# A change to a kernel

A Trainium2 kernel in raw Bass. Each change is traced through the code before it is run; then its result is given, and at the end why.

## The inputs

From the reference program:

~~~python
kernel_name = 'mk_vit_tower_postln_d2_tok_img256_r4_fbe535'
~~~

The reference program's inputs, by name, type and shape:

~~~text
x: float32 [4, 64, 56, 56]
L0_tok_W1: float32 [576, 64]
L0_tok_b1: float32 [64]
L0_tok_W2: float32 [64, 576]
L0_tok_b2: float32 [576]
L0_tok_W3: float32 [576, 64]
L0_tok_b3: float32 [64]
L0_attn_norm1_g: float32 [64]
L0_attn_norm1_b: float32 [64]
L0_attn_conv_w: float32 [64, 1, 3]
L0_attn_conv_b: float32 [64]
L0_attn_in_proj_w: float32 [256, 64]
L0_attn_ssm_conv_w: float32 [128, 1, 4]
L0_attn_ssm_conv_b: float32 [128]
L0_attn_x_proj_w: float32 [68, 128]
L0_attn_dt_proj_w: float32 [128, 4]
L0_attn_dt_proj_b: float32 [128]
L0_attn_A_log: float32 [128, 32]
L0_attn_Dp: float32 [128]
L0_attn_out_proj_w: float32 [64, 128]
L0_attn_norm2_g: float32 [64]
L0_attn_norm2_b: float32 [64]
L0_attn_mlp_w1: float32 [256, 64]
L0_attn_mlp_b1: float32 [256]
L0_attn_mlp_w2: float32 [64, 256]
L0_attn_mlp_b2: float32 [64]
L0_ffn_W1: float32 [64, 256]
L0_ffn_b1: float32 [256]
L0_ffn_Wg: float32 [256, 8]
L0_ffn_bg: float32 [8]
L0_ffn_Wd: float32 [8, 256, 64]
L0_ffn_bd: float32 [8, 64]
L1_attn_W_qkv: float32 [64, 192]
L1_attn_b_qkv: float32 [192]
L1_ffn_attention_mask: float32 [8, 1, 1, 1024]
L1_ffn_wr: float32 [64, 1]
L1_ffn_br: float32 [1]
L1_ffn_w1: float32 [64, 256]
L1_ffn_b1: float32 [256]
L1_ffn_w2: float32 [256, 64]
L1_ffn_b2: float32 [64]
~~~

## The kernel

This version passes the check below. Parts that the changes do not touch are left out, as marked.

~~~python
from contextlib import ExitStack
import concourse.bass as bass
import numpy as np
from concourse import mybir
ALU = mybir.AluOpType
ACT = mybir.ActivationFunctionType
F32 = mybir.dt.float32
BF16 = mybir.dt.bfloat16
U32 = mybir.dt.uint32
AX_X = mybir.AxisListType.X
B, C, IMG = 4, 64, 56
L = IMG * IMG
T = B * L
ROWS = 8
CH = ROWS * IMG
NJ = L // CH
PW = IMG + 2
E, N_STATE, DT_RANK = 128, 32, 4
HID = 256
N_EXP = 8
HEADS, HD = 8, 8
EPS = 1e-5
LEAD = 2
# ... lines 24 to 28 left out
    def __init__(self, sem, lead=LEAD):
        self.sem, self.lead = sem, lead
    def start(self, eng):
        eng.sem_inc(self.sem, self.lead)
    def wait(self, eng, n):
        eng.wait_ge(self.sem, n + (1 + self.lead))
    def wait_free(self, eng, n, depth=None):
        eng.wait_ge(self.sem, n + (1 + self.lead - (depth or self.lead)))
def flow(eng, count, per, lag):
    for u in range(per):
        yield lambda d, u=u: (0, u - d) if u >= d else None
    with eng.Fori(1, count) as k:
        for u in range(per):
            yield lambda d, u=u: (k, u - d) if u >= d else (k - 1, u - d + per)
    for u in range(lag):
        yield lambda d, u=u: (count - 1, u - d + per) if u < d else None
class Order:
    def __init__(self, eng, sem, per_iteration):
        self.eng, self.sem, self.per = eng, sem, per_iteration
    def at(self, iteration):
        self.base, self.k = iteration * self.per, 0
    def __call__(self, ins):
        ins.then_inc(self.sem, 1)
        self.k += 1
        assert self.k <= self.per
        self.eng.wait_ge(self.sem, self.base + self.k)
class Place:
    def __init__(self, nc, stage, ctx, sems):
        self.nc, self.stage, self.ctx, self.sems = nc, stage, ctx, sems
    def sb(self, name, shape, dt=F32):
        return self.ctx.enter_context(self.nc.sbuf_tensor(f"sb_{self.stage}_{name}", shape, dt))
    def bank(self, name, dt=F32):
        return self.ctx.enter_context(self.nc.psum_tensor(f"{self.stage}_{name}", [128, 512], dt))
    def sem(self, name):
        self.sems.append(self.nc.alloc_semaphore(name=f"{self.stage}_{name}"))
        return self.sems[-1]
    def done(self, name, lead=LEAD):
        return Done(self.sem(name), lead)
def pad_image(nc, sems, A):
    with ExitStack() as ctx:
        m = Place(nc, "pad", ctx, sems)
        img = m.sb("img", [128, 2, PW, PW])
        zeroed, loaded, stored = m.sem("zeroed"), m.sem("loaded"), m.sem("stored")
        block = ctx.enter_context(nc.Block())
# ... lines 73 to 76 left out
        def _(sp):
            sp.wait_ge(zeroed, 1)
            for h in range(2):
                for s in range(2):
                    sp.dma_start(img[C * s:C * s + C, h, 1:1 + IMG, 1:1 + IMG],
                                 A["x"][2 * h + s]).then_inc(loaded, 16)
            sp.wait_ge(loaded, 64)
            for h in range(2):
                sp.dma_start(A["xpad"][2 * h:2 * h + 2].rearrange("b c n -> (b c) n"),
# ... lines 86 to 114 stand in the diff
        def _(sp):
# ... lines 116 to 221 stand in the diff
    with ExitStack() as ctx:
        m = Place(nc, name, ctx, sems)
        center, mean = m.sb("center", [128, 128]), m.sb("mean", [128, 128])
        eps, gb, zero = m.sb("eps", [128, 1]), m.sb("gb", [128, 2]), m.sb("zero", [C, 2])
        x, sq, y, ln, rstd, nrm = (m.sb(n, [128, UNITS, NCH]) for n in ("x", "sq", "y", "ln", "rstd", "nrm"))
        ps_cen = [m.bank(f"ps_cen{u}") for u in range(UNITS)]
        ps_var = [m.bank(f"ps_var{u}") for u in range(UNITS)]
        w_in, ready, padded = m.sem("w_in"), m.sem("ready"), m.sem("padded")
        x_in = [m.sem(f"x_in{u}") for u in range(UNITS)]
        y_out = [m.sem(f"y_out{u}") for u in range(UNITS)]
        cen_mm, var_mm, squares, lns = (m.done(n, UNITS) for n in ("cen_mm", "var_mm", "squares", "lns"))
        wr, br, w_row = m.sb("wr", [128, 128]), m.sb("br", [2, 1]), m.sb("w_row", [2, UNITS, NCH])
        w_mm, w_read = m.done("w_mm", UNITS), m.done("w_read", UNITS)
        w_out = [m.sem(f"w_out{u}") for u in range(UNITS)] if router else None
        rstds, nrms, y_done = (m.done(n, UNITS) for n in ("rstds", "nrms", "y_done"))
        block = ctx.enter_context(nc.Block())
        n_w = 3 + (0 if affine is None else 4) + (2 if router else 0)
        span = L + 2 * pad
        ITER = L // NCH // 2
# ... lines 241 to 244 left out
        def columns(k, u, s, width, first):
            return bass.ds(k * (2 * NCH) + (u // 2 * NCH + (2 * s + u % 2) * width + first), NCH)
        @block.sync
        def _(sp):
# ... lines 249 to 258 left out
            for k, u in units(sp):
                cen_mm.wait_free(sp, k * UNITS + u)
                for s in range(2):
                    sp.dma_start(x[C * s:C * s + C, u, :], A[src][:, columns(k, u, s, L, 0)]).then_inc(x_in[u], 16)
        @block.tensor
        def _(pe):
# ... lines 265 to 268 left out
            for item in flow(pe, ITER, UNITS, 3 if router else 1):
# ... lines 270 to 285 left out
        def _(act):
# ... lines 287 to 290 left out
            for item in flow(act, ITER, UNITS, 2):
# ... lines 292 to 296 left out
                if item(1):
# ... lines 298 to 300 left out
                    act.activation(ln[:, v, :], ps_var[v][:, 0:NCH], ACT.Ln, bias=eps[:]).then_inc(lns.sem, 1)
# ... lines 302 to 359 left out
U_ROW, B_ROW, C_ROW, SZ_ROW, DTP_ROW = range(5)
def in_projection(nc, sems, A):
    with ExitStack() as ctx:
# ... lines 363 to 376 left out
        w_in = m.sem("w_in")
# ... lines 378 to 381 left out
        bcr_mm, bc_done, dtr_done, dt_mm, dt_done = (m.done(n, B) for n in ("bcr_mm", "bc_done", "dtr_done",
                                                                            "dt_mm", "dt_done"))
        dve_steps, dve_steps2, cleared = m.sem("dve_steps"), m.sem("dve_steps2"), m.sem("cleared")
# ... lines 385 to 388 left out
        NW = 16 * len(weights)
# ... lines 390 to 466 left out
        def _(act):
# ... lines 468 to 471 left out
            for item in flow(act, NJ, B, 2):
# ... lines 473 to 487 left out
                if item(2):
# ... lines 489 to 491 left out
                    act.activation(res[:, b, DTP_ROW, :], ps_d[:, 0:CH], ACT.Identity,
                                   bias=dt_b[:]).then_inc(dt_done.sem, 1)
# ... lines 494 to 501 left out
def step_sizes(nc, sems, A):
    with ExitStack() as ctx:
        m = Place(nc, "dts", ctx, sems)
        NU = 4
        x, u = m.sb("x", [E, NU, CH]), m.sb("u", [E, NU, CH])
        e, w, lw = m.sb("e", [E, NU, CH]), m.sb("w", [E, NU, CH]), m.sb("lw", [E, NU, CH])
        lost, ln, top = m.sb("lost", [E, CH]), m.sb("ln", [E, CH]), m.sb("top", [E, NU, CH])
# ... lines 509 to 526 left out
        def _(act):
# ... lines 528 to 530 left out
            order = Order(act, act_steps, 1)
            for item in flow(act, ITER, NU, 3):
                if item(0):
# ... lines 534 to 537 left out
                    order(act.activation(e[:, i, :], x[:, i, :], ACT.Abs))
                    act.activation(e[:, i, :], e[:, i, :], ACT.Exp, scale=-1.0).then_inc(e_done.sem, 1)
# ... lines 540 to 543 left out
                if item(2):
# ... lines 545 to 547 left out
                    act.activation(parts[:, v, :, 0, :], val[:, v, :, :], ACT.Copy).then_inc(firsts.sem, 1)
                if item(3):
                    k, v = item(3)
                    rests.wait(act, k * NU + v)
                    act.activation(parts[:, v, :, 1, :], rest[:, v, :, :], ACT.Copy).then_inc(seconds.sem, 1)
        @block.vector
        def _(dve):
            for d in (w_done, vals, rests, all_done):
                d.start(dve)
            order, order2 = Order(dve, dve_steps, 2), Order(dve, dve_steps2, 2)
            for item in flow(dve, ITER, NU, 3):
                if item(0):
                    k, i = item(0)
                    order.at(k * NU + i)
                    e_done.wait(dve, k * NU + i)
                    l_done.wait_free(dve, k * NU + i)
                    dve.tensor_scalar(w[:, i, :], e[:, i, :], 1.0, None, ALU.add).then_inc(w_done.sem, 1)
                    w_done.wait(dve, k * NU + i)
                    order(dve.scalar_tensor_tensor(lost[:], w[:, i, :], -1.0, e[:, i, :], ALU.add, ALU.subtract))
                    order(dve.scalar_tensor_tensor(top[:, i, :], x[:, i, :], 0.0, lost[:], ALU.max, ALU.subtract))
                if item(1):
                    k, v = item(1)
                    order2.at(k * NU + v)
                    l_done.wait(dve, k * NU + v)
                    all_done.wait_free(dve, k * NU + v)
                    order2(dve.scalar_tensor_tensor(ln[:], w[:, v, :], 1.0, lw[:, v, :], ALU.is_gt, ALU.mult))
                    order2(dve.tensor_tensor(val[:, v, 0, :], top[:, v, :], ln[:], ALU.add))
# ... lines 575 to 583 left out
                    dve.tensor_tensor(parts[:, v, :, 2, :], rest[:, v, :, :], parts[:, v, :, 1, :],
                                      ALU.subtract).then_inc(all_done.sem, 1)
        @block.gpsimd
        def _(pool):
            with pool.Fori(0, ITER) as k:
                for i in range(NU):
                    all_done.wait(pool, k * NU + i)
                    pool.dma_start(A["dt_parts"][:, :, :, bass.ds(k * (NU * CH) + i * CH, CH)].rearrange("e v i t -> e (v i) t"),
# ... lines 592 to 601 stand in the diff
        sel = m.sb("sel", [96, 8, 128], BF16)
        ysel = m.sb("ysel", [128, 8, 32])
        a_neg, dp = m.sb("a_neg", [128, G]), m.sb("dp", [E, 1])
# ... lines 605 to 626 stand in the diff
                sp.dma_start(t[:], A[a]).then_inc(w_in, 16)
            with sp.Fori(0, NJ) as j:
                for b in range(B):
                    p, n = b % 2, j * B + b
                    cols = bass.ds(j * CH + b * L, CH)
                    y_done.wait_free(sp, n)
                    for i in range(3):
                        for t, v in ((dtq, 0), (duq, 1)):
                            sp.dma_start(t[32 * i:32 * i + 32, p, :, :],
                                         A["dt_parts"][:, v, i, :].rearrange("(q r) t -> r q t", r=32)[:, :, cols]).then_inc(c_in[p], 16)
# ... lines 637 to 670 stand in the diff
            act.wait_ge(a_ready, 1)
            act.mul(a_neg[:], a_neg[:], -1.0).then_inc(a_ready, 1)
# ... lines 673 to 742 stand in the diff
    with ExitStack() as ctx:
        m = Place(nc, "outp", ctx, sems)
        w = m.sb("w", [E, C])
        yz, h0, h1 = m.sb("yz", [E, 2, CH]), m.sb("h0", [C, 2, CH]), m.sb("h1", [C, 2, CH])
        ps = [m.bank(f"ps{p}") for p in range(2)]
        w_in = m.sem("w_in")
        x_in = [m.sem(f"x_in{p}") for p in range(2)]
        out = [m.sem(f"out{p}") for p in range(2)]
        mm, added = m.done("mm"), m.done("added")
        block = ctx.enter_context(nc.Block())
        @block.sync
        def _(sp):
            sp.dma_start(w[:], A["out_proj_w"]).then_inc(w_in, 16)
            with sp.Fori(0, T // CH // 2) as k:
                for p in range(2):
                    added.wait_free(sp, k * 2 + p)
                    for t, a in ((yz, "yz"), (h0, "h0")):
                        sp.dma_start(t[:, p, :], A[a][:, bass.ds(k * (2 * CH) + p * CH, CH)]).then_inc(x_in[p], 16)
        @block.tensor
        def _(pe):
            mm.start(pe)
            pe.wait_ge(w_in, 16)
            with pe.Fori(0, T // CH // 2) as k:
                for p in range(2):
                    pe.wait_ge(x_in[p], k * 32 + 32)
                    added.wait_free(pe, k * 2 + p)
                    pe.matmul(ps[p][0:C, 0:CH], w[:], yz[:, p, :], start=True, stop=True).then_inc(mm.sem, 1)
        @block.vector
        def _(dve):
            added.start(dve)
            with dve.Fori(0, T // CH // 2) as k:
                for p in range(2):
                    dve.wait_ge(x_in[p], k * 32 + 32)
                    dve.wait_ge(out[p], k * 16)
                    mm.wait(dve, k * 2 + p)
                    dve.tensor_tensor(h1[:, p, :], ps[p][0:C, 0:CH], h0[:, p, :], ALU.add).then_inc(added.sem, 1)
        @block.gpsimd
        def _(pool):
            with pool.Fori(0, T // CH // 2) as k:
                for p in range(2):
                    added.wait(pool, k * 2 + p)
                    pool.dma_start(A["h1"][:, bass.ds(k * (2 * CH) + p * CH, CH)], h1[:, p, :]).then_inc(out[p], 16)
            for p in range(2):
                pool.wait_ge(out[p], 16 * (T // CH // 2))
def mlp(nc, sems, A, name, src, dst, weights, func, table, adds=(), gate=None):
    U = 4
    with ExitStack() as ctx:
        m = Place(nc, name, ctx, sems)
        w1, w2 = m.sb("w1", [128, HID]), m.sb("w2", [128, 2, 128])
        b1, b2 = m.sb("b1", [128, 2]), m.sb("b2", [C, 1])
# ... lines 793 to 796 left out
        y1, y2 = m.sb("y1", [C, U, CH]), m.sb("y2", [C, U, CH])
        ps_h = [[m.bank(f"ps_h{p}{i}") for i in range(2)] for p in range(2)]
        ps_y = [m.bank(f"ps_y{p}") for p in range(2)]
        ps_g = [m.bank(f"ps_g{p}") for p in range(2)]
        w_in, filled = m.sem("w_in"), m.sem("filled")
        x_in = [m.sem(f"x_in{u}") for u in range(U)]
        out = [m.sem(f"out{u}") for u in range(U)]
        hid_mm, hidden, y_mm, y_read, y_done = (m.done(n, U) for n in ("hid_mm", "hidden", "y_mm", "y_read", "y_done"))
        gate_mm, gates, steps = m.done("gate_mm", U), m.done("gates", U), m.sem("steps")
# ... lines 806 to 809 left out
        def _(sp):
            for t, a in ((w1, weights[0]), (b2, weights[3])):
                sp.dma_start(t[:], A[a]).then_inc(w_in, 16)
            for i in range(2):
                sp.dma_start(b1[:, i:i + 1], A[weights[1]][128 * i:128 * i + 128, :]).then_inc(w_in, 16)
                sp.dma_start(w2[:, i, :], A[weights[2]][128 * i:128 * i + 128, :]).then_inc(w_in, 16)
            with sp.Fori(0, K) as k:
                for u in range(U):
                    cols = bass.ds(k * (U * CH) + u * CH, CH)
                    y_done.wait_free(sp, k * U + u)
                    sp.dma_start(x[0:C, u, :], A[src][:, cols]).then_inc(x_in[u], 16)
# ... lines 821 to 825 left out
        def _(pe):
# ... lines 827 to 830 left out
            with pe.Fori(0, K) as k:
                for i in range(U + 1):
                    if i < U:
# ... lines 834 to 836 left out
                        for h in range(2):
                            mm = pe.matmul(ps_h[p][h][:, 0:CH], w1[:, 128 * h:128 * h + 128], x[:, i, :],
# ... lines 839 to 844 left out
                    if i >= 1:
# ... lines 846 to 848 left out
                        for h in range(2):
                            mm = pe.matmul(ps_y[p][:, 0:CH], w2[:, h, :], hid[:, p, h, :], start=h == 0, stop=h == 1)
# ... lines 851 to 907 left out
def experts(nc, sems, A):
    TT, NTT, U = 112, 4, 4
    with ExitStack() as ctx:
        m = Place(nc, "moe", ctx, sems)
        w1, b1 = m.sb("w1", [128, HID]), m.sb("b1", [128, 2])
# ... lines 913 to 925 left out
        ps_y = [m.bank(f"ps_y{i}") for i in range(3)]
        w_in, filled = m.sem("w_in"), m.sem("filled")
        x_in = [m.sem(f"x_in{u}") for u in range(U)]
        out = [m.sem(f"out{p}") for p in range(2)]
        hid_mm, hidden, logit_mm, shifted, exps = (m.done(n, U) for n in ("hid_mm", "hidden", "logit_mm",
                                                                          "shifted", "exps"))
        y_mm, y_read, wt_done, reduced = (m.done(n, 2 * NTT) for n in ("y_mm", "y_read", "wt_done", "reduced"))
        w_mm, w_copied, o_mm, t2_done = (m.done(n, U) for n in ("w_mm", "w_copied", "o_mm", "t2_done"))
        steps = m.sem("steps")
        block = ctx.enter_context(nc.Block())
        K = T // CH // U
        NW = 16 * 11
# ... lines 938 to 962 left out
            def hidden_layer(k, c):
                n = k * U + c
                pe.wait_ge(x_in[c], k * 16 + 16)
                hidden.wait_free(pe, n, 1)
                for i in range(2):
                    mm = pe.matmul(ps_h[i][:, 0:CH], w1[:, 128 * i:128 * i + 128], x[:, c, :],
                                   start=True, stop=True)
                mm.then_inc(hid_mm.sem, 1)
# ... lines 971 to 1117 left out
KT = 128
# ... lines 1119 to 1142 left out
        both, flag = m.sb("both", [1, 2]), m.sb("flag", [1, 1], I32)
        ps_peak = m.bank("ps_peak")
        v_filled = m.sem("v_filled")
        w_in, steps, filled, v_out = m.sem("w_in"), m.sem("steps"), m.sem("filled"), m.sem("v_out")
        x_in = [m.sem(f"x_in{p}") for p in range(2)]
        q_out, k_out = [m.sem(f"q_out{p}") for p in range(2)], [m.sem(f"k_out{p}") for p in range(2)]
        mm, read, split, v_mm, v_read = (m.done(n, 2 * NJ) for n in ("mm", "read", "split", "v_mm", "v_read"))
# ... lines 1150 to 1155 left out
        def store(eng, s, half, p, i, par, sem):
            for part in range(3):
                eng.dma_start(A["qk_rows"][s][bass.ds((half * 2 + p) * HEADS, HEADS), part, :, i * CH:i * CH + CH],
                              parts[C * s:C * s + C, par, part, :]).then_inc(sem[par], 16)
# ... lines 1160 to 1264 left out
        half = L // 2
# ... lines 1266 to 1285 left out
        self.NM, self.NT, self.NG = len(self.maxima), len(self.tiles), len(self.groups)
        self.first = [i == 0 or g[0] != self.groups[i - 1][0] for i, g in enumerate(self.groups)]
        self.last = self.first[1:] + [True]
        self.group_of = {i: g for g, (_, ids) in enumerate(self.groups) for i in ids}
    def order(self, attend=True, maxima=True):
        done, seen, joined_at = 0, 0, None
        for g in range(self.NG + 1 if attend else 0):
            ids = self.groups[g][1] if g < self.NG else []
            for k in range(0, len(ids), 2):
                yield "scores", ids[k:k + 2]
                seen += len(ids[k:k + 2])
                upto = min(self.NM, round(self.NM * seen / (0.93 * self.NT))) if maxima else 0
                for r in range(done, upto):
                    yield "maxima", r
                if maxima and done < self.NM <= upto:
                    yield "join", 0
                    joined_at = g
                done = upto
            if g >= 1:
                yield "weigh", g - 1
                if self.last[g - 1]:
                    yield "copy", g - 1
            if joined_at is not None and g - 1 == joined_at:
                yield "turn", 0
                joined_at = None
        if not attend:
            yield from (("maxima", r) for r in range(self.NM))
            yield "join", 0
            yield "turn", 0
# ... lines 1315 to 1319 left out
HALF = 64
def attention(nc, sems, A):
    half, n_heads = L // 2, B * HEADS
# ... lines 1323 to 1338 left out
        w_in, filled = m.sem("w_in"), m.sem("filled")
# ... lines 1340 to 1343 left out
        score_mm, exps, pv_mm = m.done("score_mm", 8), m.done("exps", 8), m.done("pv_mm", 8)
        max_mm, max_read = m.done("max_mm", 8), m.done("max_read", 8)
        joined, split, copied, steps = m.done("joined"), m.done("split"), m.done("copied"), m.sem("steps")
# ... lines 1347 to 1549 left out
    R, NR = 96, HEADS * 4 * (HD + 1) // 96
# ... lines 1551 to 1554 left out
        ln, rec, y, t3 = (m.sb(n, [C, B, CH]) for n in ("ln", "rec", "y", "t3"))
        ps = [m.bank(f"ps{b}") for b in range(B)]
        w_in = m.sem("w_in")
        x_in = [m.sem(f"x_in{b}") for b in range(B)]
        out = [m.sem(f"out{b}") for b in range(B)]
        mm, lns, recs, quots, added = (m.done(n, B) for n in ("mm", "lns", "recs", "quots", "added"))
# ... lines 1561 to 1621 left out
def pick_tokens(nc, sems, A):
    W = L // 32
# ... lines 1624 to 1626 left out
        group, before = m.sb("group", [128, 128]), m.sb("before", [128, 128])
# ... lines 1628 to 1632 left out
        zeros, upto = m.sb("zeros", [128, W]), m.sb("upto", [128, W])
        room, take, ws = m.sb("room", [128, 1]), m.sb("take", [128, W]), m.sb("ws", [128, W])
        ps, ps2 = m.bank("ps"), m.bank("ps2")
        w_in, counted, summed, steps, done, out = (m.sem("w_in"), m.sem("counted"), m.sem("summed"),
                                                   m.sem("steps"), m.sem("done"), m.sem("out"))
# ... lines 1638 to 1726 left out
    sel, ysel = np.zeros((96, 8, 128)), np.zeros((128, 8, 32))
# ... lines 1728 to 1759 left out
    A = {n: nc.dram_tensor(f"in_{n}", a.shape, mybir.dt.from_np(a.dtype), kind="ExternalInput").ap()
         for n, a in arrays.items()}
    A["out"] = nc.dram_tensor("out_0_dram", (C, T), F32, kind="ExternalOutput").ap()
    for n, shape in SCRATCH.items():
        A[n] = nc.dram_tensor(f"mid_{n}", shape, F32).ap()
# ... lines 1765 to 1814 left out
~~~

## The check

Each version is built for the chip and then run in the instruction-level simulator with its race detector on. The run must end, and the outputs must be finite and agree with the reference within bounds. A version can fail by a data race, a semaphore race, a deadlock, NaN or inf, wrong values, a read of memory that it has not written, or a refusal by the build. The simulator fills memory that was never written with NaN and refuses most reads of bytes that still belong to an earlier tile.

## Change 1, to the kernel above

~~~diff
--- before.py
+++ after.py
@@ -86,29 +86,32 @@
                              img[:, h, :, :].rearrange("p a b -> p (a b)")).then_inc(stored, 16)
             sp.wait_ge(stored, 32)
 def tokenize(nc, sems, A):
-    NT, RING = 5, 4
-    STEPS = B * NT
+    NT, RING, NPR = 5, 2, B // 2
+    STEPS = NPR * NT
     with ExitStack() as ctx:
         m = Place(nc, "tok", ctx, sems)
-        w1, w3 = m.sb("w1", [128, NT, C]), m.sb("w3", [128, NT, 128])
+        w1, w3 = m.sb("w1", [128, NT, C]), m.sb("w3", [128, NT, C])
         w2, b2 = m.sb("w2", [128, NT * 128]), m.sb("b2", [128, NT])
-        b1, b3 = m.sb("b1", [C, 1]), m.sb("b3", [C, 1])
+        b1, b3 = m.sb("b1", [128, 1]), m.sb("b3", [128, 1])
         left, right = m.sb("left", [128, B, 10 * PW]), m.sb("right", [128, B, 10 * PW])
         h1 = m.sb("h1", [128, 2, CH])
-        gate, gated = m.sb("gate", [128, RING, CH]), m.sb("gated", [128, RING, CH])
-        h0 = m.sb("h0", [C, B, CH])
+        gate, gated = m.sb("gate", [128, RING, 2, CH]), m.sb("gated", [128, NT, 2, CH])
+        h0 = m.sb("h0", [128, NPR, CH])
         psH = [m.bank(f"psH{i}") for i in range(2)]
-        psS = [m.bank(f"psS{i}") for i in range(RING)]
+        psS = [ctx.enter_context(nc.psum_tensor(f"tok_psS{i}", [128, 2, 512], F32)) for i in range(RING)]
         psO = [m.bank(f"psO{i}") for i in range(2)]
-        w_in, cleared = m.sem("w_in"), m.sem("cleared")
-        patches_in = [m.sem(f"patches_in{b}") for b in range(B)]
-        h0_out = [m.sem(f"h0_out{b}") for b in range(B)]
+        w_in, zeros = m.sem("w_in"), m.sem("zeros")
+        patches_in = [m.sem(f"patches_in{t}") for t in range(NPR)]
+        h0_out = [m.sem(f"h0_out{t}") for t in range(NPR)]
         hidden_mm, hidden, h0_done = m.done("hidden_mm"), m.done("hidden"), m.done("h0_done")
         score_mm, gates, prods, out_mm = (m.done(n, STEPS) for n in ("score_mm", "gates", "prods", "out_mm"))
         block = ctx.enter_context(nc.Block())
         rows = [128] * 4 + [64]
+        NW = 16 * 21
+        def window(k):
+            return (left, k * PW) if k < 3 else (right, 0 if k == 3 else 2 * PW)
         def patch(b, k):
-            src, off = (left, k * PW) if k < 3 else (right, 0 if k == 3 else 2 * PW)
+            src, off = window(k)
             v = src[0:rows[k], b, off:off + ROWS * PW]
             return v.rearrange("c (r w) -> c r w", w=PW)[:, :, 0:IMG]
         @block.sync
@@ -116,106 +119,116 @@
             for k in range(NT):
                 r = slice(128 * k, 128 * k + rows[k])
                 sp.dma_start(w1[0:rows[k], k, :], A["tok_W1"][r, :]).then_inc(w_in, 16)
-                sp.dma_start(w3[0:rows[k], k, :], A["tok_W3"][r, :]).then_inc(w_in, 16)
+                sp.dma_start(w3[0:rows[k], k, :], A["tok_W3"][r, 0:C]).then_inc(w_in, 16)
                 sp.dma_start(b2[0:rows[k], k:k + 1], A["tok_b2"][r, :]).then_inc(w_in, 16)
-            sp.dma_start(w2[:], A["tok_W2"]).then_inc(w_in, 16)
-            sp.dma_start(b1[:], A["tok_b1"]).then_inc(w_in, 16)
-            sp.dma_start(b3[:], A["tok_b3"]).then_inc(w_in, 16)
+            for s in range(2):
+                half = slice(C * s, C * s + C)
+                sp.dma_start(w2[half, :], A["tok_W2"][0:C, :]).then_inc(w_in, 16)
+                sp.dma_start(b1[half, :], A["tok_b1"]).then_inc(w_in, 16)
+                sp.dma_start(b3[half, :], A["tok_b3"]).then_inc(w_in, 16)
             with sp.Fori(0, NJ) as j:
-                for b in range(B):
-                    prods.wait_free(sp, j * STEPS + (b * NT + NT - 1))
+                for t in range(NPR):
+                    prods.wait_free(sp, j * STEPS + (t * NT + NT - 1))
                     base = j * (ROWS * PW)
-                    for tile, lo, off, ln in ((left, 0, 0, 580), (left, 64, 1, 579),
-                                              (right, 0, 2, 578), (right, 64, PW + 2, 520)):
-                        sp.dma_start(tile[lo:lo + 64, b, 0:ln],
-                                     A["xpad"][b][:, bass.ds(base + off, ln)]).then_inc(patches_in[b], 16)
+                    for b in (2 * t, 2 * t + 1):
+                        for tile, lo, off, ln in ((left, 0, 0, 580), (left, 64, 1, 579),
+                                                  (right, 0, 2, 578), (right, 64, PW + 2, 520)):
+                            sp.dma_start(tile[lo:lo + 64, b, 0:ln],
+                                         A["xpad"][b][:, bass.ds(base + off, ln)]).then_inc(patches_in[t], 16)
         @block.tensor
         def _(pe):
             for d in (hidden_mm, score_mm, out_mm):
                 d.start(pe)
-            pe.wait_ge(w_in, 16 * 18)
-            pe.wait_ge(cleared, 1)
-            def hidden_layer(j, b):
-                pe.wait_ge(patches_in[b], j * 64 + 64)
-                hidden.wait_free(pe, j * B + b)
+            pe.wait_ge(w_in, NW)
+            pe.wait_ge(zeros, 2)
+            def hidden_layer(j, t):
+                pe.wait_ge(patches_in[t], j * 128 + 128)
+                hidden.wait_free(pe, j * NPR + t)
                 for k in range(NT):
-                    mm = pe.matmul(psH[b % 2][0:C, 0:CH], w1[0:rows[k], k, :], patch(b, k),
-                                   start=k == 0, stop=k == NT - 1)
+                    for s in range(2):
+                        mm = pe.matmul(psH[t][C * s:C * s + C, 0:CH], w1[0:rows[k], k, :], patch(2 * t + s, k),
+                                       start=k == 0, stop=k == NT - 1, tile_position=(0, C * s))
                 mm.then_inc(hidden_mm.sem, 1)
             with pe.Fori(0, NJ) as j:
                 hidden_layer(j, 0)
                 for q in range(STEPS + 2):
                     if q < STEPS:
-                        b, k = divmod(q, NT)
+                        t, k = divmod(q, NT)
                         if k == 0:
-                            hidden.wait(pe, j * B + b)
+                            hidden.wait(pe, j * NPR + t)
                         gates.wait_free(pe, j * STEPS + q, RING)
-                        pe.matmul(psS[q % RING][:, 0:CH], w2[:, 128 * k:128 * k + 128], h1[:, b % 2, :],
-                                  start=True, stop=True).then_inc(score_mm.sem, 1)
-                        if k == 1 and b + 1 < B:
-                            hidden_layer(j, b + 1)
+                        for s in range(2):
+                            half = slice(C * s, C * s + C)
+                            mm = pe.matmul(psS[q % RING][:, s, 0:CH], w2[half, 128 * k:128 * k + 128], h1[half, t, :],
+                                           start=True, stop=True)
+                        mm.then_inc(score_mm.sem, 1)
+                        if k == 1 and t + 1 < NPR:
+                            hidden_layer(j, t + 1)
                     if q >= 2:
-                        b, k = divmod(q - 2, NT)
+                        t, k = divmod(q - 2, NT)
                         if k == 0:
-                            h0_done.wait_free(pe, j * B + b)
+                            h0_done.wait_free(pe, j * NPR + t)
                         prods.wait(pe, j * STEPS + (q - 2))
-                        pe.matmul(psO[b % 2][:, 0:CH], w3[0:rows[k], k, :], gated[0:rows[k], (q - 2) % RING, :],
-                                  start=k == 0, stop=k == NT - 1).then_inc(out_mm.sem, 1)
+                        for s in range(2):
+                            mm = pe.matmul(psO[t][C * s:C * s + C, 0:CH], w3[:, k, :], gated[:, k, s, :],
+                                           start=k == 0, stop=k == NT - 1, tile_position=(0, C * s))
+                        mm.then_inc(out_mm.sem, 1)
         @block.scalar
         def _(act):
             for d in (hidden, gates, h0_done):
                 d.start(act)
             act.preload_act_table_set("sigmoid_and_others")
-            act.wait_ge(w_in, 16 * 18)
-            act.wait_ge(cleared, 1)
-            def relu(j, b):
-                hidden_mm.wait(act, j * B + b)
-                if b >= 2:
-                    score_mm.wait(act, j * STEPS + ((b - 1) * NT - 1))
-                else:
-                    score_mm.wait_free(act, j * STEPS + ((b + 1) * NT - 1), 2 * NT)
-                act.activation(h1[0:C, b % 2, :], psH[b % 2][0:C, 0:CH], ACT.Relu, bias=b1[:]).then_inc(hidden.sem, 1)
-            def finish(j, b):
-                out_mm.wait(act, j * STEPS + (b * NT + NT - 1))
-                act.wait_ge(h0_out[b], j * 16)
-                act.activation(h0[:, b, :], psO[b % 2][0:C, 0:CH], ACT.Identity, bias=b3[:]).then_inc(h0_done.sem, 1)
+            act.wait_ge(w_in, NW)
+            def relu(j, t):
+                hidden_mm.wait(act, j * NPR + t)
+                score_mm.wait_free(act, j * STEPS + (t * NT + NT - 1), STEPS)
+                act.activation(h1[:, t, :], psH[t][:, 0:CH], ACT.Relu, bias=b1[:]).then_inc(hidden.sem, 1)
+            def finish(j, t):
+                out_mm.wait(act, j * STEPS + (t * NT + NT - 1))
+                act.wait_ge(h0_out[t], j * 32)
+                act.activation(h0[:, t, :], psO[t][:, 0:CH], ACT.Identity, bias=b3[:]).then_inc(h0_done.sem, 1)
             with act.Fori(0, NJ) as j:
                 relu(j, 0)
                 for q in range(STEPS):
-                    b, k = divmod(q, NT)
+                    t, k = divmod(q, NT)
                     r = rows[k]
                     score_mm.wait(act, j * STEPS + q)
                     prods.wait_free(act, j * STEPS + q, RING)
-                    act.activation(gate[0:r, q % RING, :], psS[q % RING][0:r, 0:CH], ACT.Sigmoid,
+                    act.activation(gate[0:r, q % RING, :, :], psS[q % RING][0:r, :, 0:CH], ACT.Sigmoid,
                                    bias=b2[0:r, k:k + 1]).then_inc(gates.sem, 1)
-                    if k == 2 and b + 1 < B:
-                        relu(j, b + 1)
-                    if k == 3 and b >= 1:
-                        finish(j, b - 1)
-                finish(j, B - 1)
+                    if k == 2 and t + 1 < NPR:
+                        relu(j, t + 1)
+                    if k == 3 and t >= 1:
+                        finish(j, t - 1)
+                finish(j, NPR - 1)
         @block.vector
         def _(dve):
             prods.start(dve)
-            dve.memset(h1[C:128, :, :], 0.0).then_inc(cleared, 1)
+            dve.memset(w3[64:128, NT - 1, :], 0.0).then_inc(zeros, 1)
+            dve.memset(gated[64:128, NT - 1, :, :], 0.0).then_inc(zeros, 1)
             with dve.Fori(0, NJ) as j:
                 for q in range(STEPS):
-                    b, k = divmod(q, NT)
+                    t, k = divmod(q, NT)
                     r = rows[k]
                     if k == 0:
-                        dve.wait_ge(patches_in[b], j * 64 + 64)
+                        dve.wait_ge(patches_in[t], j * 128 + 128)
                     gates.wait(dve, j * STEPS + q)
-                    out_mm.wait_free(dve, j * STEPS + q, RING)
-                    dve.tensor_tensor(gated[0:r, q % RING, :].rearrange("c (r w) -> c r w", w=IMG), patch(b, k),
-                                      gate[0:r, q % RING, :].rearrange("c (r w) -> c r w", w=IMG),
-                                      ALU.mult).then_inc(prods.sem, 1)
+                    out_mm.wait_free(dve, j * STEPS + q, NT)
+                    for s in range(2):
+                        mult = dve.tensor_tensor(gated[0:r, k, s, :].rearrange("c (r w) -> c r w", w=IMG),
+                                                 patch(2 * t + s, k),
+                                                 gate[0:r, q % RING, s, :].rearrange("c (r w) -> c r w", w=IMG), ALU.mult)
+                    mult.then_inc(prods.sem, 1)
         @block.gpsimd
         def _(pool):
             with pool.Fori(0, NJ) as j:
-                for b in range(B):
-                    h0_done.wait(pool, j * B + b)
-                    pool.dma_start(A["h0"][:, bass.ds(b * L + j * CH, CH)], h0[:, b, :]).then_inc(h0_out[b], 16)
-            for b in range(B):
-                pool.wait_ge(h0_out[b], 16 * NJ)
+                for t in range(NPR):
+                    h0_done.wait(pool, j * NPR + t)
+                    for s in range(2):
+                        pool.dma_start(A["h0"][:, bass.ds((2 * t + s) * L + j * CH, CH)],
+                                       h0[C * s:C * s + C, t, :]).then_inc(h0_out[t], 16)
+            for t in range(NPR):
+                pool.wait_ge(h0_out[t], 32 * NJ)
 NCH = 392
 UNITS = 4
 def layer_norm(nc, sems, A, name, src, dst, affine=None, pad=0, router=False):
@@ -592,10 +605,16 @@
                                    parts[:, i, :, :, :].rearrange("e v i t -> e (v i) t")).then_inc(out[i], 16)
             for i in range(NU):
                 pool.wait_ge(out[i], 16 * ITER)
+POOL_PAIRS = ()
 def selective_scan(nc, sems, A):
     G = E // DT_RANK
-    RING = 8
-    Y_LAG, SCAN_LAG = 6, 1
+    PER, GP = B * G // 2, G // 2
+    NDT, NDR, NH, NC = 4, 8, 16, 16
+    DT_LAG, SCAN_LAG, CH_LAG, KEEP_LAG, Y_LAG, END_LAG, STORE_LAG = 2, 3, 4, 4, 6, 9, 11
+    by_pool = [u % GP in POOL_PAIRS for u in range(PER)]
+    kind = [sum(by_pool[v] == by_pool[u] for v in range(u)) for u in range(PER)]
+    n_pool = sum(by_pool)
+    n_dve = PER - n_pool
     order_of = [8 * (i % 4) + i // 4 for i in range(G)]
     with ExitStack() as ctx:
         m = Place(nc, "scan", ctx, sems)
@@ -605,22 +624,30 @@
         dtq, duq = m.sb("dtq", [96, 2, 4, CH], BF16), m.sb("duq", [96, 2, 4, CH], BF16)
         mid = m.sb("mid", [E, 2, DTP_ROW, CH])
         last = m.sb("last", [128, B * G])
-        decay = m.sb("decay", [128, RING, CH])
-        drive = m.sb("drive", [128, RING, CH])
-        h = m.sb("h", [128, RING, CH])
-        ch = m.sb("ch", [128, RING, CH])
+        drive = m.sb("drive", [128, NDR, CH])
+        dus = m.sb("dus", [128, 2, 2, CH])
+        h = m.sb("h", [128, NH, CH])
+        ch = m.sb("ch", [128, NC, CH])
         y1, yz = m.sb("y1", [E, 2, CH]), m.sb("yz", [E, 2, CH])
-        ps_dt = [m.bank(f"ps_dt{i}") for i in range(2)]
-        ps_du = [m.bank(f"ps_du{i}") for i in range(4)]
+        ps_dt = [m.bank(f"ps_dt{i}") for i in range(NDT)]
+        ps_du = ctx.enter_context(nc.psum_tensor("scan_ps_du", [128, 2, 512], F32))
         ps_y = [m.bank(f"ps_y{i}") for i in range(2)]
         w_in, a_ready, cleared = m.sem("w_in"), m.sem("a_ready"), m.sem("cleared")
         c_in = [m.sem(f"c_in{p}") for p in range(2)]
         out = [m.sem(f"out{p}") for p in range(2)]
-        spread, driven, decays = m.done("spread"), m.done("driven", 4), m.done("decays")
-        scans, weighted, y_mm = m.done("scans", RING), m.done("weighted", RING), m.done("y_mm", RING)
-        kept = m.done("kept", B * G)
-        y_done, steps = m.done("y_done"), m.sem("steps")
+        dt_mm, du_mm, decays = m.done("dt_mm", NDT), m.done("du_mm"), m.done("decays")
+        driven, spread, pooled = m.done("driven"), m.done("spread"), m.done("pooled")
+        scans, weighted, y_mm = m.done("scans", NH), m.done("weighted", NH // 2), m.done("y_mm", NC // 4)
+        kept, y_done, steps = m.done("kept", PER), m.done("y_done"), m.sem("steps")
         block = ctx.enter_context(nc.Block())
+        def both(a):
+            return a.unsqueeze(1).broadcast_to([128, 2, CH])
+        def read_before(pe, j, u):
+            v = (u - 1) % PER
+            if by_pool[v]:
+                spread.wait(pe, (j if u else j - 1) * n_pool + kind[v])
+            else:
+                driven.wait(pe, (j if u else j - 1) * n_dve + kind[v])
         @block.sync
         def _(sp):
             for t, a in ((sel, "c_sel"), (ysel, "c_ysel"), (a_neg, "A_log"), (dp, "Dp")):
@@ -637,34 +664,45 @@
                     sp.dma_start(mid[:, p, :, :], A["mamba"][:, 0:DTP_ROW, cols]).then_inc(c_in[p], 16)
         @block.tensor
         def _(pe):
-            spread.start(pe)
-            y_mm.start(pe)
+            for d in (dt_mm, du_mm, y_mm):
+                d.start(pe)
             pe.wait_ge(w_in, 64)
-            with pe.Fori(0, NJ) as j:
-                for i in range(B * G + Y_LAG):
-                    if i < B * G:
-                        b, s = i // G, j * (B * G) + i
-                        p, g = b % 2, order_of[i % G]
-                        if i % G == 0:
-                            pe.wait_ge(c_in[p], (j * 2 + b // 2 + 1) * 112)
-                        decays.wait_free(pe, s)
-                        driven.wait_free(pe, s)
-                        pe.matmul(ps_dt[i % 2][:, 0:CH], sel[:, g % 8, :], dtq[:, p, g // 8, :],
-                                  start=True, stop=True)
-                        pe.matmul(ps_du[i % 4][:, 0:CH], sel[:, g % 8, :], duq[:, p, g // 8, :],
-                                  start=True, stop=True).then_inc(spread.sem, 1)
-                    if i >= Y_LAG:
-                        i2 = i - Y_LAG
-                        b, s = i2 // G, j * (B * G) + i2
-                        p, (q, r) = b % 2, divmod(order_of[i2 % G], 8)
-                        if i2 % G == 0:
-                            y_done.wait_free(pe, j * B + b)
-                        weighted.wait(pe, s)
-                        pe.matmul(ps_y[p][32 * q:32 * q + 32, 0:CH], ysel[:, r, :], ch[:, i2 % RING, :],
-                                  start=r == 0, stop=r == 7, tile_position=(0, 32 * q)).then_inc(y_mm.sem, 1)
+            for item in flow(pe, NJ, PER, Y_LAG):
+                if item(0):
+                    j, u = item(0)
+                    b = u // GP
+                    p = b % 2
+                    if u % GP == 0:
+                        pe.wait_ge(c_in[p], (j * 2 + b // 2 + 1) * 112)
+                    read_before(pe, j, u)
+                    for e in range(2):
+                        g = order_of[(2 * u + e) % G]
+                        mult = pe.matmul(ps_du[:, e, 0:CH], sel[:, g % 8, :], duq[:, p, g // 8, :],
+                                         start=True, stop=True)
+                    mult.then_inc(du_mm.sem, 1)
+                if item(DT_LAG):
+                    j, u = item(DT_LAG)
+                    p = u // GP % 2
+                    scans.wait_free(pe, j * (2 * PER) + (2 * u + 1), NDT)
+                    for i in (2 * u, 2 * u + 1):
+                        g = order_of[i % G]
+                        pe.matmul(ps_dt[i % NDT][:, 0:CH], sel[:, g % 8, :], dtq[:, p, g // 8, :],
+                                  start=True, stop=True).then_inc(dt_mm.sem, 1)
+                if item(Y_LAG) and item(Y_LAG)[1] % 2:
+                    j, u = item(Y_LAG)
+                    b, p = u // GP, u // GP % 2
+                    if u % GP == 1:
+                        y_done.wait_free(pe, j * B + b)
+                    weighted.wait(pe, j * PER + u)
+                    for i in range(2 * u - 2, 2 * u + 2):
+                        q, r = divmod(order_of[i % G], 8)
+                        mult = pe.matmul(ps_y[p][32 * q:32 * q + 32, 0:CH], ysel[:, r, :], ch[:, i % NC, :],
+                                         start=r == 0, stop=r == 7, tile_position=(0, 32 * q))
+                    mult.then_inc(y_mm.sem, 1)
         @block.scalar
         def _(act):
             decays.start(act)
+            spread.start(act)
             act.preload_act_table_set("natural_log_exp_and_others")
             act.wait_ge(w_in, 64)
             act.activation(a_neg[:], a_neg[:], ACT.Exp).then_inc(a_ready, 1)
@@ -673,70 +711,89 @@
             act.wait_ge(a_ready, 2)
             act.wait_ge(cleared, 1)
             kept.start(act)
-            with act.Fori(0, NJ) as j:
-                for i in range(B * G + 2):
-                    if i < B * G:
-                        s, g = j * (B * G) + i, order_of[i % G]
-                        spread.wait(act, s)
-                        scans.wait_free(act, s, RING)
-                        act.activation(decay[:, i % RING, :], ps_dt[i % 2][:, 0:CH], ACT.Exp,
-                                       scale=a_neg[:, g:g + 1]).then_inc(decays.sem, 1)
-                    if i >= 2:
-                        scans.wait(act, j * (B * G) + (i - 2))
-                        act.activation(last[:, i - 2:i - 1], h[:, (i - 2) % RING, CH - 1:CH],
-                                       ACT.Copy).then_inc(kept.sem, 1)
+            for item in flow(act, NJ, PER, KEEP_LAG):
+                if item(0) and by_pool[item(0)[1]]:
+                    j, u = item(0)
+                    du_mm.wait(act, j * PER + u)
+                    pooled.wait_free(act, j * n_pool + kind[u])
+                    act.activation(dus[:, kind[u] % 2, :, :], ps_du[:, :, 0:CH], ACT.Copy).then_inc(spread.sem, 1)
+                if item(DT_LAG):
+                    j, u = item(DT_LAG)
+                    for i in (2 * u, 2 * u + 1):
+                        dt_mm.wait(act, j * (2 * PER) + i)
+                        dst, g = ps_dt[i % NDT][:, 0:CH], order_of[i % G]
+                        act.activation(dst, dst, ACT.Exp, scale=a_neg[:, g:g + 1]).then_inc(decays.sem, 1)
+                if item(KEEP_LAG):
+                    j, u = item(KEEP_LAG)
+                    scans.wait(act, j * (2 * PER) + (2 * u + 1))
+                    s = 2 * u % NH
+                    act.activation(last[:, 2 * u:2 * u + 2], h[:, s:s + 2, CH - 1], ACT.Copy).then_inc(kept.sem, 1)
         @block.vector
         def _(dve):
             for d in (driven, scans, y_done):
                 d.start(dve)
             dve.memset(last[:], 0.0).then_inc(cleared, 1)
             dve.wait_ge(w_in, 64)
-            order = Order(dve, steps, B)
-            def finish(j, b):
-                p = b % 2
-                y_mm.wait(dve, j * (B * G) + (b * G + G - 1))
-                order(dve.scalar_tensor_tensor(y1[:, p, :], mid[:, p, U_ROW, :], dp[:], ps_y[p][:, 0:CH], ALU.mult, ALU.add))
-                dve.wait_ge(out[p], (j * 2 + b // 2) * 16)
-                dve.tensor_tensor(yz[:, p, :], y1[:, p, :], mid[:, p, SZ_ROW, :], ALU.mult).then_inc(y_done.sem, 1)
-            with dve.Fori(0, NJ) as j:
-                order.at(j)
-                for i in range(B * G + SCAN_LAG):
-                    if i < B * G:
-                        b, s = i // G, j * (B * G) + i
-                        if i % G == 0:
-                            dve.wait_ge(c_in[b % 2], (j * 2 + b // 2 + 1) * 112)
-                        spread.wait(dve, s)
-                        scans.wait_free(dve, s, RING)
-                        dve.tensor_tensor(drive[:, i % RING, :], ps_du[i % 4][:, 0:CH], mid[:, b % 2, B_ROW, :],
+            order = Order(dve, steps, 1)
+            for item in flow(dve, NJ, PER, END_LAG):
+                if item(0):
+                    j, u = item(0)
+                    b = u // GP
+                    if u % GP == 0:
+                        dve.wait_ge(c_in[b % 2], (j * 2 + b // 2 + 1) * 112)
+                    if not by_pool[u]:
+                        du_mm.wait(dve, j * PER + u)
+                        scans.wait_free(dve, j * (2 * PER) + (2 * u + 1), NDR)
+                        s = 2 * u % NDR
+                        dve.tensor_tensor(drive[:, s:s + 2, :], ps_du[:, :, 0:CH], both(mid[:, b % 2, B_ROW, :]),
                                           ALU.mult).then_inc(driven.sem, 1)
-                    if i >= SCAN_LAG:
-                        i2 = i - SCAN_LAG
-                        s = j * (B * G) + i2
-                        driven.wait(dve, s)
-                        decays.wait(dve, s)
-                        kept.wait_free(dve, s, B * G)
-                        weighted.wait_free(dve, s, RING)
-                        dve.tensor_tensor_scan(h[:, i2 % RING, :], decay[:, i2 % RING, :], drive[:, i2 % RING, :],
-                                               last[:, i2:i2 + 1], ALU.mult, ALU.add).then_inc(scans.sem, 1)
-                    if i >= G and i % G == 10:
-                        finish(j, i // G - 1)
-                finish(j, B - 1)
+                if item(SCAN_LAG):
+                    j, u = item(SCAN_LAG)
+                    if by_pool[u]:
+                        pooled.wait(dve, j * n_pool + kind[u])
+                    else:
+                        driven.wait(dve, j * n_dve + kind[u])
+                    kept.wait_free(dve, j * PER + u, PER)
+                    weighted.wait_free(dve, j * PER + u, NH // 2)
+                    for i in (2 * u, 2 * u + 1):
+                        decays.wait(dve, j * (2 * PER) + i)
+                        dve.tensor_tensor_scan(h[:, i % NH, :], ps_dt[i % NDT][:, 0:CH], drive[:, i % NDR, :],
+                                               last[:, i:i + 1], ALU.mult, ALU.add).then_inc(scans.sem, 1)
+                if item(END_LAG) and item(END_LAG)[1] % GP == GP - 1:
+                    j, u = item(END_LAG)
+                    b = u // GP
+                    p = b % 2
+                    order.at(j * B + b)
+                    y_mm.wait(dve, j * (PER // 2) + u // 2)
+                    order(dve.scalar_tensor_tensor(y1[:, p, :], mid[:, p, U_ROW, :], dp[:], ps_y[p][:, 0:CH], ALU.mult, ALU.add))
+                    dve.wait_ge(out[p], (j * 2 + b // 2) * 16)
+                    dve.tensor_tensor(yz[:, p, :], y1[:, p, :], mid[:, p, SZ_ROW, :], ALU.mult).then_inc(y_done.sem, 1)
         @block.gpsimd
         def _(pool):
             weighted.start(pool)
-            def store(j, b):
-                y_done.wait(pool, j * B + b)
-                pool.dma_start(A["yz"][:, bass.ds(j * CH + b * L, CH)], yz[:, b % 2, :]).then_inc(out[b % 2], 16)
-            with pool.Fori(0, NJ) as j:
-                for i in range(B * G):
-                    b, s = i // G, j * (B * G) + i
-                    scans.wait(pool, s)
-                    y_mm.wait_free(pool, s, RING)
-                    pool.tensor_tensor(ch[:, i % RING, :], h[:, i % RING, :], mid[:, b % 2, C_ROW, :],
+            pooled.start(pool)
+            for item in flow(pool, NJ, PER, STORE_LAG):
+                if item(0) and by_pool[item(0)[1]]:
+                    j, u = item(0)
+                    b = u // GP
+                    pool.wait_ge(c_in[b % 2], (j * 2 + b // 2 + 1) * 112)
+                    spread.wait(pool, j * n_pool + kind[u])
+                    scans.wait_free(pool, j * (2 * PER) + (2 * u + 1), NDR)
+                    s = 2 * u % NDR
+                    pool.tensor_tensor(drive[:, s:s + 2, :], dus[:, kind[u] % 2, :, :], both(mid[:, b % 2, B_ROW, :]),
+                                       ALU.mult).then_inc(pooled.sem, 1)
+                if item(CH_LAG):
+                    j, u = item(CH_LAG)
+                    scans.wait(pool, j * (2 * PER) + (2 * u + 1))
+                    y_mm.wait_free(pool, j * (PER // 2) + u // 2, NC // 4)
+                    s, c = 2 * u % NH, 2 * u % NC
+                    pool.tensor_tensor(ch[:, c:c + 2, :], h[:, s:s + 2, :], both(mid[:, u // GP % 2, C_ROW, :]),
                                        ALU.mult).then_inc(weighted.sem, 1)
-                    if i >= G and i % G == 12:
-                        store(j, b - 1)
-                store(j, B - 1)
+                if item(STORE_LAG) and item(STORE_LAG)[1] % GP == GP - 1:
+                    j, u = item(STORE_LAG)
+                    b = u // GP
+                    y_done.wait(pool, j * B + b)
+                    pool.dma_start(A["yz"][:, bass.ds(j * CH + b * L, CH)], yz[:, b % 2, :]).then_inc(out[b % 2], 16)
             for p in range(2):
                 pool.wait_ge(out[p], 16 * 2 * NJ)
 def out_projection(nc, sems, A):
~~~

### Trace

1. Hunks, in order.
- Tokenize setup: images handled in pairs; `NPR`=2, `STEPS`=10, `RING`=2; `w3` narrower; `gated` has five slots; `psS` is two 2-bank tensors; `cleared` becomes `zeros`; `NW`=16*21.
- Tokenize queues: weight loads, patches, two column halves in `psH`/`psO`, row halves in the score matmul, one gate over two banks, paired products and stores.
- Scan setup: `POOL_PAIRS`=(), 64 pairs, `ps_dt` of 4 banks, 2-bank `ps_du`, `drive` 8, `h` 16, `ch` 16; `decay` removed.
- Scan queues: `flow` with lags on PE, ACT, DVE and Pool; exp in place in PSUM; one C product and one `last` copy per pair.

2. Tokenize loads. Five k trips issue three DMAs each, 15, and two halves issue three each, 6; 21 in all, which equals `NW`. `b1`, `b3` and `w2` get both partition halves. `w3[0:64, 4]` is loaded and rows 64:128 come from the memset. `gated[64:128, 4]` is zeroed too, and later products write only `0:r` with r=64. The PE waits `zeros` >= 2, so every byte of the K=128 output matmul has a writer.

3. Patch bounds. The largest window starts at 2*58=116; its last element is 116+7*58+55=577. `right` low rows hold 0..577 and `left` high rows 0..578. For k=3 the last read is 461, below 520. All are written.

4. Do the patch counts agree? Four DMAs by two images is 128 per j and t, and PE and DVE wait j*128+128. SP refills after `prods` of the same t one trip earlier: at j=1, t=0 it needs product 4. That product follows gate, score, relu and the hidden matmuls, so PE reads are finished as well, and no waiter of the old count remains.

5. Can the two column halves destroy each other's sums? `psH[t]` gets partitions 0:64 and 64:128 in interleaved groups, each with its own start at k=0. The Trainium skill's PSUM page says the clear covers only the quadrants written. Halves use quadrants 0-1 and 2-3, so they are independent; the same holds for `psO`. The score halves use K rows 0:64 and 64:128, different row tiles, but s selects different banks: [128,2,512] fp32 is 4096 bytes per partition. Row tiles never share one. Banks: 2+4+2=8.

6. Tokenize slots. Score q waits gate q-2; gate q waits product q-2; product q waits output q-5, matching slot k of five. `relu(j,t)` waits score of the same t one trip back. `hidden.wait_free` has lead 2, so n-2 is the same t in the previous j. `h0_done` does likewise for `psO[t]`. `h0_out[t]` grows 32 per j and ACT waits j*32 before rewriting, with both DMAs finished.

7. Tokenize progress. PE issues hidden 1 at q=1; ACT runs `relu(j,1)` after gate 2; PE needs it at q=5. `finish(j,0)` at q=8 needs output 4, which PE issues at q=6, requiring only product 4. Output 9 is issued at q=11, after all scores. DVE at q=5 needs output 0, from PE q=2. No cycle.

8. Scan indices. PER=64, GP=16, `by_pool` all False, `kind[u]`=u, `n_dve`=64, `n_pool`=0. Branches on `dus`, `spread` and `pooled` never issue, so `dus` is never read.

9. `ps_du` reuse. `read_before` at j=0,u=0 asks n=-1, value 2, which `driven.start` gives. At j=0,u=5 it asks drive 4. At j=3,u=0 it asks 2*64+63=191, the previous pair. DVE has therefore read both banks before PE writes them, and DVE waits `du_mm`, attached to the second matmul; matmuls complete in order.

10. `ps_dt` reuse. For pair u, PE waits scan (2u+1)-4=2u-3, covering bank users 2u-4 and 2u-3. ACT waits `dt_mm` i, rewrites the bank in fp32, then `decays` i releases DVE. ACT may read and write PSUM in a 4-byte dtype. The scan takes one PSUM tensor, with `drive` and the `last` pointer in SBUF, within the one-PSUM-input rule. Counts start with lead 4 and match two increments per pair.

11. Does the scan overwrite `h` before ACT copies its last column? DVE waits `weighted` u-8 and `kept` u-64, so nothing names ACT's copy of pair u-8. But `decays.wait` for 2u is met at ACT step u+2, while that copy sits at ACT step u-4. ScalarE's queue is strict FIFO according to the skill, so the decay completion lies behind the copy. Closed by `decays.wait`.

12. Other rings. `drive` pair u waits scan 2u-7, pair u-4, of four pair slots. For `ch`, pair u waits y group u//2-4, the pairs eight back. `y_mm` increments once per odd u: pair 15 gives index 7, and DVE's wait for b=0 is 15//2=7. `last` for pair u is written after its scan and read next j after `kept` u-64. The first read has its memset ordered through `cleared` and `kept.start`.

13. y sums: i=0..3 are q=0..3 with r=0, so each quadrant starts once and ends at r=7. `ps_y[p]` is reopened at u%16==1, before the even pair's deferred matmuls as well, after `y_done` b-2.

14. Could the lags lock? At step t, PE needs drive t-1, scans of pair t-4 (DVE step t-1) and weighted t-6 (Pool step t-2). ACT needs dt t-2 of PE step t, and scans t-4. DVE scans t-3, exponentiated at ACT step t-1. Pool needs scans t-4. `y_done` for b-2 is at DVE step 16b-8, ahead of PE step 16b wanting `c_in`. Last trips: DVE epilogue u=8 gives 8-9+64=63; Pool u=10 gives 63. Every chain points backwards or to earlier work in the same step.

15. `mid`, `dtq` and `duq` are refilled after `y_done` b-2. That follows `y_mm`, hence Pool's C product, DVE's B products and earlier PE reads. Seven DMAs make 112; both waiters have passed before refill. Pool's C read arrives through scans, driven and DVE's own `c_in` wait.

16. Operand shapes: `both(...)` gives [128,2,448] beside matching slices; the copy has [128,2] on both sides. GpSimd touches only SBUF. Scan banks are 4+2+2=8. The new rings, at most 28,672 bytes each, leave much room. Acceptance of the AP helper methods and inferred row position 64 is builder behaviour not printed.

17. The forecast is a pass. The riskiest new access is the scan's overwrite of an `h` slot whose last column ACT copies; `decays.wait(dve, j * (2 * PER) + i)` closes it through ScalarE's FIFO. Some doubt remains for builder rules.

Verdict before the run: it passes the check (chance of passing: 88 in 100).

### Result

The version passed the check. It also gave the right result on a Trainium2 chip.

## Why change 1 passed

A near version failed with a data race:

~~~text
RaceCondition: Single-core race (core 0)
WRITE(sb_scan_drive) without proper synchronization with prior op READ(sb_scan_drive) which is DVE instruction #846, but this WRITE is only synchronized with DVE instructions through #845.
[cut]
~~~

From that version to this one:

~~~diff
--- before.py
+++ after.py
@@ -610,5 +610,5 @@
     G = E // DT_RANK
     PER, GP = B * G // 2, G // 2
-    NDT, NDR, NH, NC = 4, 10, 12, 16
+    NDT, NDR, NH, NC = 4, 8, 16, 16
     DT_LAG, SCAN_LAG, CH_LAG, KEEP_LAG, Y_LAG, END_LAG, STORE_LAG = 2, 3, 4, 4, 6, 9, 11
     by_pool = [u % GP in POOL_PAIRS for u in range(PER)]
~~~

The easiest place to break is the join between two `j` trips in the scan's rings. Slots come from the local pair number, `s = 2*u % NDR`, while waits count globally, `scans.wait_free(dve, j * (2 * PER) + (2 * u + 1), NDR)`. They agree only if the ring size divides `2 * PER` = 128. This rule comes from the code.

`NDT, NDR, NH, NC = 4, 8, 16, 16` all divide 128. At j=1, u=0 the wait covers scan 129-8=121. Slots 0 and 1 of `drive` were last read by scans 120 and 121, so the wait is exact.

The near version has `NDR` 10 and `NH` 12. There the wait covers only 129-10=119, while 120 % 10 = 0, so scan 120 was the last reader of slot 0. That fits the message: a `sb_scan_drive` write ordered after DVE #845 but not after the read by #846. That #846 is scan 120 is likely; the message gives no slots. #845 is then not scan 119 but the drive product of pair 63, which DVE issues between scans 119 and 120 and which `du_mm.wait` covers through `read_before`.

By the same count `h` with 12 slots would also be short: at j=1, u=0 `weighted` reaches pair 58, while slot 0 was last used by pair 60 (not run as a separate fault). The chip result of the near version is not run.

The trace in hindsight. The forecast was right. Steps 9 to 12 carry it: the waits cover the PSUM and SBUF rings. Step 12, "of four pair slots", has the right distance, but no step tests whether the slots and counts of `drive` and `h` still agree across `j`, which is where the near version failed. Step 11 closes ACT's copy of `h` correctly: copy at ACT step u-4, exp at u+2.

Step 10, "Counts start with lead 4", is false except for `dt_mm`: `decays` starts at 2 and `scans` at `NH`=16. The scan distance 2u-3 still holds.

The result settles step 16's doubt about the AP helpers and the inferred row position, and step 17's about builder rules.

To carry over. When ring slots use an index local to one loop trip but waits use a global count at a fixed distance, the ring size, check that each ring size divides the uses per trip, and run the first reuse after the trip boundary by hand.
